# A change to a kernel

A Trainium2 kernel in Tile. Each change is traced through the code before it is run; then its result is given, and at the end why.

## The inputs

From the reference program:

~~~python
kernel_name = 'mk_conv_preact_d4_conv_nhwc192_1dd14b'
~~~

The reference program's inputs, by name, type and shape:

~~~text
x: float32 [8, 56, 56, 192]
L0_conv_p_w: float32 [576, 192]
L0_conv_p_b: float32 [576]
L0_conv_q_w: float32 [576, 192]
L0_conv_q_b: float32 [576]
L0_conv_v_w: float32 [576, 192]
L0_conv_v_b: float32 [576]
L0_conv_o_w: float32 [192, 576]
L0_conv_o_b: float32 [192]
L0_conv_slope: float32 [1, 576]
L0_conv_t1_w0: float32 [32, 1]
L0_conv_t1_b0: float32 [32]
L0_conv_t1_ws: float32 [3, 32, 32]
L0_conv_t1_bs: float32 [3, 32]
L0_conv_t1_wo: float32 [576, 32]
L0_conv_t1_bo: float32 [576]
L0_conv_t2_w0: float32 [32, 1]
L0_conv_t2_b0: float32 [32]
L0_conv_t2_ws: float32 [3, 32, 32]
L0_conv_t2_bs: float32 [3, 32]
L0_conv_t2_wo: float32 [576, 32]
L0_conv_t2_bo: float32 [576]
L1_conv_gamma: float32 [192]
L1_conv_beta: float32 [192]
L1_conv_w_qkv: float32 [192, 576]
L1_conv_b_qkv: float32 [576]
L1_conv_rel_table: float32 [169, 6]
L1_conv_w_proj: float32 [192, 192]
L1_conv_b_proj: float32 [192]
L1_conv_mask_matrix: float32 [64, 49, 49]
L2_conv_W_in: float32 [192, 384]
L2_conv_b_in: float32 [384]
L2_conv_conv_w: float32 [384, 1, 3, 3]
L2_conv_ln_g: float32 [384]
L2_conv_ln_b: float32 [384]
L2_conv_W_out: float32 [384, 192]
L2_conv_b_out: float32 [192]
L3_conv_dw_kernel: float32 [7, 7, 1, 192]
L3_conv_dw_bias: float32 [192]
L3_conv_ln_gamma: float32 [192]
L3_conv_ln_beta: float32 [192]
L3_conv_w0: float32 [192, 768]
L3_conv_b0: float32 [768]
L3_conv_w1: float32 [768, 192]
L3_conv_b1: float32 [192]
L3_conv_gamma: float32 [192]
~~~

## The kernel

This version passes the check below. Parts that the changes do not touch are left out, as marked.

~~~python
from contextlib import ExitStack
import numpy as np
import concourse.bass as bass
import concourse.tile as tile
from concourse import mybir
from concourse.masks import make_identity
from concourse._compat import with_exitstack
F32 = mybir.dt.float32
AF = mybir.ActivationFunctionType
ALU = mybir.AluOpType
AX = mybir.AxisListType
PSUM = bass.MemoryType.PSUM
DRAM = bass.MemoryType.DRAM
B, H, W, C = 8, 56, 56, 192
NT = H * W
HC = 96
TT = 392
NTT = NT // TT
D1 = 576
DCH = [(0, 128), (128, 128), (256, 128), (384, 128), (512, 64)]
NSUB = D1 // 64
PASSES = [((0, 1), (0, 1, 2, 3)), ((2, 3), (4, 5, 6, 7)), ((4,), (8,))]
DPERM = [128 * c + 32 * (s % 4) + i for cs, ss in PASSES[:2] for s in ss for c in cs for i in range(32)]
DPERM += range(512, D1)
HEADS, HD, WN = 6, 32, 49
PW, GW = 64 + WN, 4 * (64 + WN)
XR = 12 * GW + 64 - WN
CPERM = [6 * (q // 2) + 2 * j + q % 2 for j in range(3) for q in range(64)]
_CHANNELS = {
# ... lines 30 to 35 left out
IN_ORDER = {mybir.EngineType.PE, mybir.EngineType.Activation, mybir.EngineType.DVE}
C2 = 384
EXP = 768
NPAIR = H // 2
NB = NPAIR + 3
WS = 64
QR = 56 * 64
OP = 2 * WS
BAND = 4 * OP
BL = BAND + OP
CG = 16
# ... lines 47 to 50 left out
NH = NT // 2
NTH = NH // TT
PH = NPAIR // 2
_VECS = [
# ... lines 55 to 60 left out
VOFF = {}
NV = 0
# ... lines 63 to 65 left out
def _reversed(ap):
    dims = [list(d) for d in ap.ap]
    step, num = dims[-1]
    return bass.AP(ap.tensor, ap.offset + (num - 1) * step, dims[:-1] + [[-step, num]])
@with_exitstack
def kernel_body(ctx: ExitStack, tc: tile.TileContext, a: dict, out: bass.AP):
    nc = tc.nc
    nimg = a["x"].shape[0]
    const = ctx.enter_context(tc.tile_pool(name="const", bufs=1))
    dram = ctx.enter_context(tc.tile_pool(name="dram", bufs=1, space=DRAM))
    def load_halves(pool, src, name):
        t = pool.tile([128, 3, NH], F32, name=name)
        for s in range(2):
            nc.sync.dma_start(
                t[64 * s:64 * s + 64], src.rearrange("(j p) n -> p j n", p=64)[:, :, s * NH:(s + 1) * NH]
            )
        return t
    def resident(name, eng=nc.sync, pool=const):
        t = pool.tile(list(a[name].shape), F32, name=name + "_sb", bufs=1)
        eng.dma_start(t, a[name])
        return t
    vecs = resident("vecs")
    gmath = resident("gmath")
    def vec(name, i=0, rows=128):
        o = VOFF[name] + i
        return vecs[0:rows, o:o + 1]
    ident = const.tile([128, 128], F32, name="ident")
    make_identity(nc, ident)
    eps5 = const.tile([128, 1], F32, name="eps5")
    nc.gpsimd.memset(eps5, 1e-5)
    eps6 = const.tile([128, 1], F32, name="eps6")
    nc.gpsimd.memset(eps6, 1e-6)
    lsb = const.tile([128, 3], F32, name="lsb")
# ... lines 99 to 101 left out
    coef = [dram.tile([NSUB, 111, 64], F32, name=f"coef{i}") for i in range(2)]
    none = dram.tile([QR], F32, name="none")
    left, right = (dram.tile([(nimg * W + 64) * NSUB, QR], F32, name=n) for n in ("left", "right"))
    qv_row = lambda b, s: (b * NSUB + s) * W
    toep_row = lambda s: nimg * NSUB * W + 64 * s
    x1 = [dram.tile([C, NT], F32, name=f"x1_{b}") for b in range(nimg)]
    bmask = dram.tile([8, 128, 3 * 4 * 2 * WN], F32, name="bmask")
    wgd = dram.tile([128, 3, 3 * C], F32, name="wgd")
    zd = [dram.tile([OP, C, NB], F32, name=f"zd{b}") for b in range(nimg)]
    yd = [dram.tile([OP, C, NPAIR], F32, name=f"yd{b}") for b in range(nimg)]
    x2 = [dram.tile([C, NT], F32, name=f"x2_{b}") for b in range(nimg)]
    pd = [dram.tile([128, C2, P2], F32, name=f"pd{b}") for b in range(nimg)]
    md = [dram.tile([2 * W, C2, NPAIR], F32, name=f"md{b}") for b in range(nimg)]
    xd = [dram.tile([128, 3, NH], F32, name=f"xd{b}") for b in range(nimg)]
    def gn_piece(st, x, t):
        for j in range(3):
            nc.vector.bn_stats(st[:, j, t], x[:, j, bass.ts(t, TT)])
    def gn_aggregate(st, mv):
        nc.vector.bn_aggr(mv, st.rearrange("p j t s -> p (j t s)"))
    def gn_finish(mv, sc, sh, pool, psum, ptag):
        n = mv.shape[1]
        def over_groups(v, name):
            if ptag == "mm":
                ps = psum.tile([128, 512], F32, name=name, tag="mm", bufs=3)
            elif ptag == "y":
                ps = psum.tile([128, TT], F32, name=name, tag="y")
            elif ptag == "gn":
                ps = psum.tile([128, 3], F32, name=name, tag="gn", bufs=1)
            else:
                ps = psum.tile([128, 2, 512], F32, name=name, tag=ptag)[:, 0]
            nc.tensor.matmul(ps[:, 0:n], gmath, v, start=True, stop=True)
            return ps[:, 0:n]
        mean = pool.tile([128, n], F32, name="gh_mean")
        nc.vector.tensor_copy(mean, over_groups(mv[:, :, 0], "gh_m"))
        d = pool.tile([128, n], F32, name="gh_d")
# ... lines 137 to 143 left out
    def run(steps):
        for _ in steps:
            pass
    def ln_pieces(st, yl, ns):
        for n in ns:
            nc.vector.bn_stats(st[:, n], yl[:, :, n])
    def ln_var(st, nch, pool):
        P, _, n, _ = st.shape
        new = lambda name: pool.tile([P, 2, PH], F32, name=name)[:, :, 0:n]
        mean, d, var = new("ln_mean"), new("ln_d"), new("ln_var")
        nc.vector.tensor_tensor(mean, st[:, :, :, 1], st[:, :, :, 4], ALU.add)
        nc.vector.tensor_tensor(d, st[:, :, :, 1], st[:, :, :, 4], ALU.subtract)
        nc.vector.tensor_tensor(d, d, d, ALU.mult)
        nc.vector.tensor_tensor(var, st[:, :, :, 2], st[:, :, :, 5], ALU.add)
        nc.vector.tensor_scalar(var, var, 1.0 / nch, None, ALU.mult)
        nc.vector.scalar_tensor_tensor(var, d, 0.25, var, ALU.mult, ALU.add)
        return mean, var
    def ln_rows(mean, var, eps, pool):
        P, _, n = var.shape
        new = lambda name: pool.tile([P, 2, PH], F32, name=name)[:, :, 0:n]
        rs, mr = new("ln_rs"), new("ln_mr")
        nc.scalar.activation(rs, var, AF.Sqrt, bias=eps[0:P])
        nc.vector.reciprocal(rs, rs)
        nc.vector.scalar_tensor_tensor(mr, mean, -0.5, rs, ALU.mult, ALU.mult)
        return rs, mr
    def in_halves(st):
        return st.rearrange("p (s n) k -> p s n k", s=2)
    def toeplitz_rows(psum, pool, rows):
        pos = pool.tile([32, 111], F32, name="pos", bufs=1)
        nc.scalar.dma_start(pos, a["pos"])
        wsT = pool.tile([32, 2, 3, 32], F32, name="wsT", bufs=1)
        nc.scalar.dma_start(wsT, a["wsT"])
        woT = pool.tile([32, 2, D1], F32, name="woT", bufs=1)
        nc.scalar.dma_start(woT, a["woT"])
        so = VOFF["slope"]
        pw = pool.tile([128, 5, 56], F32, name="pw", bufs=1)
# ... lines 180 to 191 left out
        dec = pool.tile([128, 5, 111], F32, name="dec", bufs=1)
# ... lines 193 to 195 left out
        for i in range(2):
            m = f"m{i + 1}_"
            h = pool.tile([32, 111], F32, name=f"h{i}")
# ... lines 199 to 201 left out
        for l in range(3):
            yield
            for i in range(2):
                ps = psum.tile([128, 2, 512], F32, name="hps", tag="qv")
                nc.tensor.matmul(ps[0:32, 0, 0:111], wsT[:, i, l, :], hs[i], start=True, stop=True)
                hs[i] = pool.tile([32, 111], F32, name=f"h{i}")
# ... lines 208 to 210 left out
        cts = [pool.tile([111, D1], F32, name=f"ct{i}", bufs=1) for i in range(2)]
        for c, (d0, M) in enumerate(DCH):
            yield
            cos = []
            for i in range(2):
                ps = psum.tile([128, 2, 512], F32, name="aps", tag="qv")
                nc.tensor.matmul(ps[0:M, 0, 0:111], woT[:, i, d0:d0 + M], hs[i], start=True, stop=True)
                co = pool.tile([128, 111], F32, name=f"co{i}")
# ... lines 219 to 223 left out
            for i in range(2):
                ps = psum.tile([128, 2, 512], F32, name="cps0", tag="qv")
# ... lines 226 to 229 left out
        zero = pool.tile([128, QR // 128], F32, name="zero", bufs=1)
        nc.gpsimd.memset(zero, 0.0)
        nc.scalar.dma_start(none.rearrange("(p n) -> p n", p=128), zero)
        parts = [z[toep_row(0):].rearrange("(s k) n -> k s n", k=64) for z in (left, right)]
        def row(i, w0):
            nc.sync.dma_start(
                parts[i][w0], coef[i][:, 55 - w0:111 - w0].rearrange("s l d -> s (l d)")
            )
        def zeros(i, k):
            nc.sync.dma_start(parts[i][k], none.partition_broadcast(NSUB))
        rows += [lambda i=i, k=k: zeros(i, k) for i in range(2) for k in range(W, 64)]
        rows += [lambda i=i, w0=w0: row(i, w0) for i in range(2) for w0 in range(W)]
    def build_bias_mask(psum, pool, masks):
        rev = pool.tile([WN, WN], F32, name="rev", bufs=1)
        nc.gpsimd.dma_start(rev, a["rev49"])
        raw = pool.tile([WN, HEADS, WN], F32, name="raw", bufs=1)
        tab = a["rel"]
        for i in range(7):
            for h in range(HEADS):
                nc.gpsimd.dma_start(
                    raw[7 * i:7 * i + 7, h].rearrange("p (i j) -> p i j", i=7),
                    bass.AP(tab.tensor, tab.offset + 13 * i + 169 * h, [[1, 7], [13, 7], [1, 7]]),
                )
        yield
        bt = pool.tile([128, HEADS, WN], F32, name="bt", bufs=1)
        nc.vector.memset(bt, 0.0)
        bp = psum.tile([128, 2, 512], F32, name="bp", tag="qv")[0:WN, 0, 0:HEADS * WN]
        nc.tensor.matmul(bp, rev, raw.rearrange("p h m -> p (h m)"), start=True, stop=True)
        for r in range(2):
            nc.vector.tensor_copy(bt[64 * r:64 * r + WN].rearrange("p h m -> p (h m)"), bp)
        mask = a["mask"].rearrange("(g q r) n m -> g r n q m", q=4, r=2)
        mks = []
        def load(g):
            mk = pool.tile([128, 4, WN], F32, name="mk")
            nc.gpsimd.memset(mk, 0.0)
            for r in range(2):
                nc.gpsimd.dma_start(mk[64 * r:64 * r + WN], mask[g, r])
            mks.append(mk)
        def add(g):
            bm = pool.tile([128, 3, 2, 2, 2, WN], F32, name="bmt", bufs=1)
            for h in range(HEADS):
                nc.vector.tensor_tensor(
                    bm[:, h % 3, h // 3], mks[g].rearrange("p (z y) m -> p y z m", z=2),
                    bt[:, h:h + 1].unsqueeze(1).to_broadcast([128, 2, 2, WN]), ALU.add,
                )
            nc.gpsimd.dma_start(bmask[g], bm.rearrange("p a b y z m -> p (a b y z m)"))
        load(0)
        masks += [lambda g=g: (load(g + 1) if g < 7 else None, add(g)) for g in range(8)]
    def layer0_load(b, pool):
        x = pool.tile([128, 3, NH], F32, name="x0")
        nc.gpsimd.dma_start(x, a["x"][b])
        return x
    def layer0_in(b, x, pool, psum):
        sc, sh = scsh[:, 0, b:b + 1], scsh[:, 1, b:b + 1]
        st = pool.tile([128, 3, NTH, 6], F32, name="gh_st")
        for t in range(NTH):
            for j in range(3):
                nc.vector.bn_stats(st[:, j, t], x[:, j, bass.ts(t, TT)])
                yield
        mv = pool.tile([128, 2], F32, name="gh_mv")
# ... lines 290 to 292 left out
        of = [psum.tile([128, 2, 512], F32, name=n, tag="qv")[:, 0, 0:1] for n in ("gh_m", )]
        nc.tensor.matmul(of[0], gmath, mv[:, 0:1], start=True, stop=True)
        mean, d = (pool.tile([128, 1], F32, name=n) for n in ("gh_mean", "gh_d"))
# ... lines 296 to 301 left out
        of.append(psum.tile([128, 2, 512], F32, name="gh_v", tag="qv")[:, 0, 0:1])
# ... lines 303 to 307 left out
        for t in range(NTH):
            xs = x[:, :, bass.ts(t, TT)]
            (nc.gpsimd if b else nc.vector).tensor_scalar(xs, xs, sc, sh, ALU.mult, ALU.add)
            if t < 2:
                yield
    def layer0_qv(b, x, pool, psum, w_qv, b_qv, between):
        lv, rv = (
            z[qv_row(b, 0):qv_row(b, 0) + NSUB * W].rearrange("(s h) (w d) -> s h w d", h=W, d=64) for z in (left, right)
        )
        later = []
        def multiply(i, s0, s1, acts):
            n = 64 * (s1 - s0)
            for s in range(2):
                eng = (nc.vector, nc.gpsimd)[s]
                eng.tensor_tensor(acts[s][:, 0, 0:n], acts[s][:, 0, 0:n], acts[s][:, 1, 0:n], ALU.mult)
            for s in range(2):
                h0 = H // 2 * s + 2 * i
                qv = acts[s][:, 0, 0:n].rearrange("t (s d) -> t s d", d=64)
                nc.sync.dma_start(lv[s0:s1, h0:h0 + 2].rearrange("s h w d -> (h w) s d"), qv)
                for r in range(2):
                    nc.sync.dma_start(rv[s0:s1, :, h0 + r].rearrange("s w d -> w s d"), qv[r * W:(r + 1) * W])
        for i in range(PH):
            for at, (s0, s1) in enumerate(((0, 5), (5, NSUB))):
                n = 64 * (s1 - s0)
                ps = [psum.tile([2 * W, 2, 512], F32, name=f"qv{s}", tag="qv") for s in range(2)]
                for which in range(2):
                    for j in range(3):
                        for s in range(2):
                            nc.tensor.matmul(
                                ps[s][:, which, 0:n], x[64 * s:64 * s + 64, j, bass.ts(i, 2 * W)],
                                w_qv[64 * s:64 * s + 64, j, which, 64 * s0:64 * s1], start=(j == 0), stop=(j == 2),
                            )
                acts = [pool.tile([2 * W, 2, 320], F32, name="act", bufs=14) for _ in range(2)]
                for s in range(2):
                    nc.vector.tensor_tensor(
                        acts[s][:, :, 0:n], ps[s][:, :, 0:n], b_qv[:, :, 64 * s0:64 * s1], ALU.add
                    )
                for s in range(2):
                    nc.scalar.activation(acts[s][:, :, 0:n], acts[s][:, :, 0:n], AF.Silu)
                for step in later:
                    step()
                later = [lambda now=(i, s0, s1, acts): multiply(*now)]
                for step in between[2 * i + at]:
                    step()
        later[0]()
    def layer0_block(b, s, raws):
        raw = [raws.tile([128, QR], F32, name=n) for n in ("lt", "rt")]
        rows_qv, rows_t = qv_row(b, s), toep_row(s)
        for t, z, even, odd in ((raw[0], left, rows_t, rows_qv), (raw[1], right, rows_qv, rows_t)):
            one = z[even:even + 64]
            nc.sync.dma_start(
                t, bass.AP(one.tensor, one.offset, [[QR, 64], [(odd - even) * QR, 2], [1, QR]]),
            )
        return raw
    def layer0_operand(copy, raw, name, bufs, d0, nu, pool):
        c = pool.tile([128, 2, 8, W], F32, name=name, bufs=bufs)
        copy(c[:, 0:nu], raw.rearrange("p (w u d) -> p u d w", u=nu, d=64 // nu)[:, :, d0:d0 + 8])
        return c
    def layer0_products(op, nu, lc, rc):
        for i in range(8):
            for u in range(nu):
                nc.tensor.matmul(op[64 * u:64 * u + W, i, :], lc[:, u, i], rc[:, u, i], start=True, stop=True)
    def layer0_gate(g, chunks, o, x, xn, pool, psum, w_p, w_o):
        for t in range(NTH):
            ts = bass.ts(t, TT)
            gated = []
            for u, c in enumerate(chunks):
                d0, M = DCH[c]
                ps = psum.tile([128, 2, 512], F32, name="pj", bufs=1)
# ... lines 377 to 382 left out
                pp = pool.tile([128, 2, TT], F32, name=f"pp{u}", bufs=1)
                nc.scalar.activation(pp[0:M], ps[0:M, :, 0:TT], AF.Silu, bias=vec("p_b", c, M))
                ot = psum.tile([128, 2, 512], F32, name="ot", bufs=1)
# ... lines 386 to 395 left out
            for j in range(3):
                y = psum.tile([128, TT], F32, name="y")
# ... lines 398 to 409 left out
    def layer0_gate_last(c, o, x, xn, st, pool, psum, w_p, w_o):
        d0, M = DCH[c]
        for t in range(0, NTH, 2):
            ps = psum.tile([128, 2, 512], F32, name="pj", bufs=1)
            for j in range(3):
                for s in range(2):
                    for u in range(2):
                        nc.tensor.matmul(
                            ps[64 * u:64 * u + 64, s, 0:TT], w_p[64 * s:64 * s + 64, j, d0:d0 + M],
                            xn[64 * s:64 * s + 64, j, bass.ts(t + u, TT)], start=(j == 0), stop=(j == 2),
                        )
            pp = pool.tile([128, 2, TT], F32, name="pp0", bufs=1)
            nc.scalar.activation(pp, ps[:, :, 0:TT], AF.Silu, bias=vec("p_b", c))
            ot = psum.tile([128, 2, 512], F32, name="ot", bufs=1)
# ... lines 424 to 430 left out
            for j in range(3):
                if j == 0:
                    ys = [psum.tile([128, TT], F32, name="y") for _ in range(2)]
                else:
                    both = psum.tile([128, 2, 512], F32, name="yl", tag=("pj", "ot")[j - 1], bufs=1)
# ... lines 436 to 442 left out
                if j == 0:
                    for u in range(2):
                        xs = x[:, j, bass.ts(t + u, TT)]
                        nc.vector.tensor_tensor(xs, xs, ys[u], ALU.add)
                else:
# ... lines 448 to 452 left out
    def layer0_mix(pool, raws, psum, ops, w_p, w_o, loaded):
        def load(b):
            x = pool.tile([128, 3, NH], F32, name="x0")
            nc.sync.dma_start(x, a["x"][b])
            return x
        def normed(b, x):
            xn = pool.tile([128, 3, NH], F32, name="xn0", bufs=1)
            nc.vector.tensor_scalar(xn, x, scsh[:, 0, b:b + 1], scsh[:, 1, b:b + 1], ALU.mult, ALU.add)
            return xn
        def store(b, x):
            for s in range(2):
                nc.sync.dma_start(
                    x1[b].rearrange("(j p) n -> p j n", p=64)[:, :, s * NH:(s + 1) * NH], x[64 * s:64 * s + 64]
                )
# ... lines 467 to 473 left out
        def right_operand():
            i = len(rcs)
            if i < len(todo):
                b, s, d0, nu = todo[i]
                blocks.append(layer0_block(b, s, raws) if d0 == 0 else blocks[-1])
                rcs.append(layer0_operand(copies[i % 2], blocks[i][1], "rc", 3, d0, nu, pool))
        def left_operand():
            i = len(lcs)
            if i < len(todo):
                lcs.append(layer0_operand(nc.gpsimd.tensor_copy, blocks[i][0], "lc", 2, *todo[i][2:], pool))
# ... lines 484 to 487 left out
        for b in range(nimg):
            for g, (chunks, subs) in enumerate(PASSES):
# ... lines 490 to 492 left out
                def between():
                    done[0] += 1
                    while done[1] * groups < left_over * done[0]:
                        next(gate, None)
                        done[1] += 1
                o = pool.tile([120, H, 128], F32, name="o")
                if not x:
                    x.append(load(0))
                for at in range(0, 64 // nu * len(subs), 8):
                    right_operand()
                    layer0_products(ops[n % 2], nu, lcs[n], rcs[n])
                    left_operand()
                    part = 64 * (nu - 1) + W
                    if g < 2:
                        copies[n % 2](o[0:part, :, at:at + 8], ops[n % 2][0:part].rearrange("p d h -> p h d"))
                    else:
                        two = o[0:part, 0:H // 2].rearrange("p (q i) (u d) -> p q u i d", i=7, u=2)
                        copies[n % 2](
                            two[:, :, :, :, at:at + 8],
                            ops[n % 2][0:part].rearrange("p d (q u i) -> p q u i d", u=2, i=7),
                        )
# ... lines 514 to 527 left out
                if g == 2:
                    st = pool.tile([128, 3, NTH, 6], F32, name="gh_st")
# ... lines 530 to 538 left out
    def layer1_weights(pool, psum):
        w_qkv = resident("w_qkv", nc.gpsimd, pool)
        w_proj = resident("w_proj", nc.gpsimd, pool)
        ones2 = pool.tile([128, 128], F32, name="ones2", bufs=1)
# ... lines 543 to 546 left out
        bv = pool.tile([HC, 2], F32, name="bv", bufs=1)
        for which, t in ((0, bq), (2, bv)):
            ps = psum.tile([128, 2, 512], F32, name="bias", tag="qv")[:, 0]
# ... lines 550 to 559 left out
        ps = psum.tile([128, 2, 512], F32, name="bias", tag="qv")[:, 0]
# ... lines 561 to 572 left out
        for which in range(3):
            yield
            cs = slice(which * C, (which + 1) * C)
            ps = psum.tile([128, 2, 512], F32, name="wmean", tag="qv")[:, 0, 0:C]
# ... lines 577 to 581 left out
        nc.gpsimd.dma_start(wgd, w_qkv)
    def rolled(dram_image, tile_image, g, store, queues=(nc.sync,)):
        d = dram_image.rearrange("(j p) (h w) -> p j h w", p=64, w=W)
        g0 = 7 * g
        for s, rows in ((0, ((g0, g0 + 7),)), (1, ((21, 25), (25, 28)) if g == 3 else ((g0, g0 + 7),))):
            for h0, h1 in rows:
                r0 = (28 * s + h0 + 3) % H
                sb, dr = tile_image[64 * s:64 * s + 64, :, h0:h1], d[:, :, r0:r0 + h1 - h0]
                eng = queues[s % len(queues)]
                eng.dma_start(dr, sb) if store else eng.dma_start(sb, dr)
    def layer1_image(pool):
        return pool.tile([128, 3, H // 2, W], F32, name="x1")
    def in_slots(xr, at):
        v = xr[:, at:at + GW]
        dims = [list(d) for d in v.ap]
        return bass.AP(v.tensor, v.offset, [dims[0], [PW, 4], [64, 2], [1, WN]])
    def in_pairs(z):
        return z.rearrange("p (k z t) -> p k z t", z=2, t=WN)
    def layer1_norm(b, x, pool, psum, consts, first=False):
        ones32, sel = consts[4:]
        xr = pool.tile([128, XR], F32, name="xr")
# ... lines 603 to 606 left out
        rs = pool.tile([128, TT], F32, name="rs1", bufs=1)
        msq = pool.tile([128, TT], F32, name="msq", bufs=1)
# ... lines 609 to 628 left out
        def squares(g, sq):
            for z in range(2):
                src = blocks[:, g].rearrange("p c (k n) -> p c k n", n=PW)[:, :, :, 64 * z:64 * z + WN]
                nc.scalar.activation(
                    sq[:, z].rearrange("p c (k t) -> p c k t", t=WN), src, AF.Square
                )
                yield
        def finish(rows):
            nc.vector.tensor_scalar(rs[rows], rs[rows], 0.0, 1e-5, ALU.max, ALU.add)
            yield
            nc.scalar.activation(rs[rows], rs[rows], AF.Sqrt)
            yield
            nc.vector.reciprocal(rs[rows], rs[rows])
            yield
        def scaled(g):
            bp = psum.tile([128, 512], F32, name="rstd", tag="mm", bufs=3)[:, 0:TT]
            nc.tensor.matmul(bp, sel[32 * g:32 * g + 32], rs[32 * g:32 * g + 32], start=True, stop=True)
            for z in range(2):
                xs = blocks[:, g].rearrange("p c (k n) -> p c k n", n=PW)[:, :, :, 64 * z:64 * z + WN]
                by = bp[:, 4 * WN * z:4 * WN * (z + 1)].rearrange("p (k t) -> p k t", t=WN)
                by = by.unsqueeze(1).to_broadcast([128, 3, 4, WN])
                nc.vector.tensor_tensor(xs, xs, by, ALU.mult)
        for g0, n in ((0, 1), (1, 1), (2, 2)) if first else ((0, 2), (2, 2)):
            sqs = []
            for g in range(g0, g0 + n):
                yield from windows(g)
                sqs.append(pool.tile([128, 2, 3, 4 * WN], F32, name="sq", bufs=2))
                yield from squares(g, sqs[-1])
            ps = psum.tile([128, 512], F32, name="stat", tag="mm", bufs=3)
# ... lines 658 to 687 left out
    def layer1_scores(g, xr, pool, psum, S, es, consts):
        wg, bq = consts[0:2]
        qk = [pool.tile([HC, 2, 2, TT], F32, name=f"qk{s}", bufs=1) for s in range(2)]
        v = [pool.tile([128, 4, C], F32, name=f"v{s}") for s in range(2)]
        def project(which, m):
            ps = [psum.tile([128, 512], F32, name="qk_ps", tag="mm", bufs=3)[0:HC, 0:TT] for s in range(2)]
# ... lines 694 to 707 left out
        def values(k0):
            ps = [psum.tile([128, 512], F32, name="v_ps", tag="mm", bufs=3)[:, 0:2 * C] for s in range(2)]
# ... lines 710 to 724 left out
        def scores(s):
            bm = pool.tile([128, 24, WN], F32, name="bm")
            nc.sync.dma_start(bm.rearrange("p a b -> p (a b)"), bmask[4 * s + g])
            for y, hh, r, p, z in np.ndindex(2, 2, 3, 2, 2):
                at = WN * (2 * (2 * y + p) + z)
                nc.tensor.matmul(
                    S[64 * p:64 * p + WN, 8 * r + 4 * hh + 2 * y + z, 0:WN],
                    qk[s][32 * r:32 * r + 32, 0, hh, at:at + WN], qk[s][32 * r:32 * r + 32, 1, hh, at:at + WN],
                    start=True, stop=True,
                )
            ev = es[g % 2][s][:, :, 0:WN]
            nc.vector.tensor_tensor(ev, S[:, :, 0:WN], bm, ALU.add)
            mx = pool.tile([128, 24], F32, name="mx")
            nc.vector.tensor_reduce(mx, ev, AX.X, ALU.max)
            nc.gpsimd.tensor_tensor(ev, ev, mx.unsqueeze(2).to_broadcast([128, 24, WN]), ALU.subtract)
        def exponents(s):
            ev = es[g % 2][s][:, :, 0:WN]
            nc.scalar.activation(ev, ev, AF.Exp)
        def shares(s):
            ev = es[g % 2][s][:, :, 0:WN]
            sm = pool.tile([128, 24], F32, name="sm")
            nc.vector.tensor_reduce(sm, ev, AX.X, ALU.add)
            nc.vector.reciprocal(sm, sm)
            nc.gpsimd.tensor_tensor(ev, ev, sm.unsqueeze(2).to_broadcast([128, 24, WN]), ALU.mult)
        each = lambda f: [lambda s=s: f(s) for s in range(2)]
        return v, dict(
            Q=[lambda which=which, m=m: project(which, m) for which in range(2) for m in range(2)],
            V=[lambda k0=k0: values(k0) for k0 in (0, 2)], E=each(scores),
        ), dict(X=each(exponents), Y=each(shares))
    def layer1_mix(g, x, v, pool, psum, es, consts, st):
        w_proj, bpr = consts[2:4]
        ets = [pool.tile([128, 12, 128], F32, name="et") for _ in range(2)]
        oa = [pool.tile([HC, 2, TT], F32, name=f"oa{s}", bufs=1) for s in range(2)]
        def turn(s, i):
            e, et = es[g % 2][s], ets[s]
            tp = psum.tile([128, 512], F32, name="et_ps", tag="et", bufs=2)
            for k in range(4):
                at = 8 * i + 2 * k
                nc.tensor.transpose(
                    tp[:, 128 * k:128 * k + 128], e[:, at:at + 2].rearrange("p a b -> p (a b)"), ident
                )
            dst = et[:, 4 * i:4 * i + 4].rearrange("p a b -> p (a b)")
# ... lines 767 to 770 left out
        def mix(s):
            et = ets[s]
            po = [psum.tile([128, 512], F32, name="po", tag="et", bufs=2)[0:HC, 0:TT] for _ in range(2)]
# ... lines 774 to 788 left out
        def project(j):
            ps = psum.tile([128, 512], F32, name="pr", tag="mm", bufs=3)[:, 0:TT]
# ... lines 791 to 801 left out
        def statistics(j):
            nc.vector.bn_stats(st[:, j, g], x[:, j, 7 * g:7 * g + 7].rearrange("p h w -> p (h w)"))
        return dict(
            T=[lambda s=s, i=i: turn(s, i) for s in range(2) for i in range(3)],
            P=[lambda s=s: mix(s) for s in range(2)], R=[lambda j=j: project(j) for j in range(3)],
        ), [lambda j=j: statistics(j) for j in range(3)]
    def layer2_image(b, xpool, queue):
        x = xpool.tile([128, 3, R2, W], F32, name="x2")
        nc.gpsimd.memset(x[0:64, :, 0], 0.0)
        nc.gpsimd.memset(x[64:128, :, R2 - 3:R2], 0.0)
        src = x2[b].rearrange("(j p) (h w) -> p j h w", p=64, w=W)
        queue.dma_start(x[0:64, :, 1:R2], src[:, :, 0:R2 - 1])
        queue.dma_start(x[64:128, :, 0:R2 - 3], src[:, :, R2 - 1:H])
        return x
    def layer2_scale(b, x, pool):
        sc, sh = scsh2[:, 0, b:b + 1], scsh2[:, 1, b:b + 1]
        xn = pool.tile([128, 3, R2, 64], F32, name="xn2")
        nc.gpsimd.memset(xn[:, :, :, W:64], 0.0)
        tc.keep_in_program_order(nc.vector.tensor_scalar(xn[:, :, :, 0:W], x, sc, sh, ALU.mult, ALU.add))
        nc.gpsimd.memset(xn[0:64, :, 0, 0:W], 0.0)
        nc.gpsimd.memset(xn[64:128, :, R2 - 3:R2, 0:W], 0.0)
        return xn
    def layer2_in(b, xn, pool, psum, w_in, b_in, halfway):
        pt = pool.tile([128, C2, P2], F32, name="pt")
        nh = R2 // 2
        for i in range(nh):
            ns = 2 if i + nh < P2 else 1
            ps = psum.tile([128, 2, 512], F32, name="pin")
# ... lines 830 to 836 left out
            dims = [list(z) for z in pt.ap]
            dst = bass.AP(pt.tensor, pt.offset + i, [dims[0], [nh, ns], [P2, C2]])
            nc.vector.tensor_tensor(dst, ps[:, 0:ns, 0:C2], b_in[:, v, 0:ns], ALU.add)
            if i == nh // 2:
                halfway()
        n = CG2 if b + 1 == nimg else 0
        if n:
            nc.sync.dma_start(pd[b][:, 0:n], pt[:, 0:n])
        nc.sync.dma_start(pd[b][:, n:C2], pt[:, n:C2])
    def layer2_mix(first):
        band = a["band2"]
        with ExitStack() as st:
            pool = st.enter_context(tc.tile_pool(reuse_waits="tile", name="mx", bufs=2))
            psum = st.enter_context(tc.tile_pool(reuse_waits="tile", name="mxp", bufs=2, space=PSUM))
            ema = resident("ema", nc.gpsimd, pool)
            NG = nimg * NPAIR
            dec = pool.tile([128, CG2 * nimg, NPAIR], F32, name="dec2", bufs=1)
# ... lines 854 to 856 left out
            def load(g):
                cs = slice(g * CG2, (g + 1) * CG2)
                wt = pool.tile([128, CG2, 256], F32, name="wt2")
                src = bass.AP(band.tensor, band.offset + g * CG2 * BL2, [[1, 128], [BL2, CG2], [1, 256]])
                n, queues = (CG2, (nc.sync,)) if g else (4, (nc.sync, nc.gpsimd, nc.scalar))
                nc.sync.dma_start(wt[:, 0:n], src[:, 0:n])
                zc = pool.tile([128, nimg, CG2, P2], F32, name="zc2")
                for b in range(nimg):
                    queues[b % len(queues)].dma_start(zc[:, b], pd[b][:, cs])
                if n < CG2:
                    nc.sync.dma_start(wt[:, n:CG2], src[:, n:CG2])
                return wt, zc
            def front(c4, wt, zc):
                ps = psum.tile([128, 2, 512], F32, name="cv2")
# ... lines 871 to 877 left out
                loc, rows, sums = (
                    pool.tile([128, 4 * NG], F32, name=z, bufs=n) for z, n in (("loc", 6), ("rows", 3), ("sums", 6))
# ... lines 880 to 894 left out
            def back(c4, yc, loc, sums):
                ps = psum.tile([2 * W, 2, 512], F32, name="mx2")
# ... lines 897 to 911 left out
            for g in range(n + 1):
                if g + 1 < n:
                    loaded.append(load(g + 1))
                yc = pool.tile([2 * W, nimg, CG2, NPAIR], F32, name="yc2") if g else None
# ... lines 916 to 926 left out
    def layer2_load(b, pool):
        ml = pool.tile([2 * W, C2, NPAIR], F32, name="ml", bufs=1)
        nc.sync.dma_start(ml, md[b])
        return ml
    def layer2_scaled(k, s, ml, rs, mr, n, pool):
        yt = pool.tile([2 * W, 4, C2], F32, name="yt2")
        for i in range(min(4, PH - 4 * k)):
            z, scale, shift = ml[:, :, PH * s + 4 * k + i], rs[:, s, n + i:n + i + 1], mr[:, s, n + i:n + i + 1]
            if i % 2 == 0:
                nc.vector.tensor_scalar(yt[:, i], z, scale, shift, ALU.mult, ALU.add)
            else:
                nc.scalar.activation(yt[:, i], z, AF.Identity, bias=shift, scale=scale)
        return yt
    def layer2_turned(k, s, yt, y, psum):
        nn = min(4, PH - 4 * k)
        for m in range(3):
            tp = psum.tile([128, 4, 2 * W], F32, name="tp2")
            for i in range(nn):
                nc.tensor.transpose(tp[:, i], yt[:, i, 128 * m:128 * m + 128], ident[0:2 * W, 0:2 * W])
            nc.scalar.activation(
                y[:, m, s, 0:2 * W * nn], tp[:, 0:nn].rearrange("p i n -> p (i n)"), AF.Identity,
                bias=vec("be2", m), scale=vec("g2", m),
            )
    def layer2_out(k, j, y, x, psum, w_out):
        n0 = 4 * k
        nt = 2 * W * min(4, PH - n0)
        ps = psum.tile([128, 512], F32, name="po2")
        for m in range(3):
            for s in range(2):
                nc.tensor.matmul(
                    ps[64 * s:64 * s + 64, 0:nt], w_out[:, m, 64 * j:64 * j + 64], y[:, m, s, 0:nt],
                    start=(m == 0), stop=(m == 2),
                )
        xs = x[:, j, 2 * W * n0:2 * W * n0 + nt]
        nc.vector.scalar_tensor_tensor(xs, ps[:, 0:nt], vec("b_out", j), xs, ALU.add, ALU.add)
    def layer3_in(b, x, zp, pool, psum):
        sc = pool.tile([128, 1], F32, name="sc3")
        sh = pool.tile([128, 1], F32, name="sh3")
        st = pool.tile([128, 3, NTH, 6], F32, name="gh_st")
        mv = pool.tile([128, 1, 2], F32, name="gh_mv")
# ... lines 967 to 981 left out
        for j in range(3):
            zt = pool.tile([OP, 64, NB], F32, name="zt")
            nc.gpsimd.memset(zt[:, :, 0:1], 0.0)
            nc.gpsimd.memset(zt[:, :, NB - 1:NB], 0.0)
            for m0 in range(0, PH + 1, 4):
                yield
                tp = psum.tile([OP, 4, 2, 64], F32, name="zps")
# ... lines 989 to 1002 left out
    def convolve(first, dwb):
        band = a["band"]
        with ExitStack() as st:
            pool = st.enter_context(tc.tile_pool(reuse_waits="tile", name="cv", bufs=2))
            psum = st.enter_context(tc.tile_pool(reuse_waits="tile", name="cvp", bufs=3, space=PSUM))
            for g in range(C // CG):
                cs = slice(g * CG, g * CG + CG)
                wt = pool.tile([OP, CG, BAND], F32, name="wt")
# ... lines 1011 to 1013 left out
                zc = pool.tile([OP, nimg, CG, NB], F32, name="zc")
# ... lines 1015 to 1018 left out
                yc = pool.tile([OP, nimg, CG, NPAIR], F32, name="yc")
                for c4 in range(0, CG, 4):
                    ps = psum.tile([OP, 2, 512], F32, name="cps")
# ... lines 1022 to 1041 left out
    def layer3_load(b, pool):
        yl = pool.tile([OP, C, NPAIR], F32, name="yl")
        nc.sync.dma_start(yl, yd[b])
        return yl
    def add_bias(y, dwb):
        nc.gpsimd.tensor_tensor(y, y, dwb.unsqueeze(2).to_broadcast(list(y.shape)), ALU.add)
    def layer3_image(b, pool):
        x = pool.tile([128, 3, NH], F32, name="x3")
        nc.sync.dma_start(x, xd[b])
        return x
    def layer3_norm(yl, pool, psum, dwb):
        y = pool.tile([128, 3, NH], F32, name="y3")
        yield y
        st = pool.tile([OP, NPAIR, 6], F32, name="ln_st")
# ... lines 1056 to 1065 left out
        def scaled(i0):
            yt = pool.tile([OP, 4, 3, 2, 64], F32, name="yt3")
            for i in range(min(4, PH - i0)):
                for s in range(2):
                    k = i if first else i0 + i
                    nc.vector.tensor_scalar(
                        yt[:, i, :, s], yl[:, :, PH * s + i0 + i].rearrange("p (j c) -> p j c", j=3),
                        rs[:, s, k:k + 1], mr[:, s, k:k + 1], ALU.mult, ALU.add,
                    )
            return yt
        ready = None
        for i0 in range(0, PH + 4, 4):
# ... lines 1078 to 1084 left out
            if ready is not None:
                i1 = i0 - 4
                ni = min(4, PH - i1)
                for j in range(3):
                    tp = psum.tile([128, 4, OP], F32, name="tp3")
# ... lines 1090 to 1102 left out
    def layer3_out(b, y, x, pool, psum, between):
        for t in range(NTH):
            ts = bass.ts(t, TT)
            hid = pool.tile([128, 6, 2, TT], F32, name="hid")
            for m in range(6):
                ps = psum.tile([128, 2, 512], F32, name="ph")
# ... lines 1109 to 1117 left out
            for j in range(3):
                ps = psum.tile([128, TT], F32, name="po3")
# ... lines 1120 to 1125 left out
                z = pool.tile([128, TT], F32, name="z3")
# ... lines 1127 to 1134 left out
    scsh, scsh1, scsh2 = (const.tile([128, 2, nimg], F32, name=n) for n in ("scsh", "scsh1", "scsh2"))
    mv1, mv2 = (const.tile([128, nimg, 2], F32, name=n) for n in ("mv1", "mv2"))
    bq, bpr = (const.tile([p, n], F32, name=z) for p, n, z in ((HC, 2, "bq"), (128, 3, "bpr")))
    raws = ExitStack()
    blocks = raws.enter_context(tc.tile_pool(reuse_waits="tile", name="raws", bufs=2, side="right"))
    with ExitStack() as st:
        pool = st.enter_context(tc.tile_pool(reuse_waits="tile", name="qv", bufs=2))
        psum = st.enter_context(tc.tile_pool(reuse_waits="tile", name="qvp", bufs=4, space=PSUM))
        w_qv = resident("w_qv", nc.scalar, pool)
        b_qv = pool.tile([2 * W, 2, D1], F32, name="b_qv", bufs=1)
        nc.scalar.dma_start(b_qv.rearrange("p a d -> p (a d)"), a["b_qv"].partition_broadcast(2 * W))
        tz = st.enter_context(tc.tile_pool(reuse_waits="tile", name="tz", bufs=2))
# ... lines 1147 to 1156 left out
        def pop(todo, n=1):
            for _ in range(min(n, len(todo))):
                todo.pop(0)()
# ... lines 1160 to 1183 left out
    with ExitStack() as st:
        pool = st.enter_context(tc.tile_pool(reuse_waits="tile", name="mix", bufs=2))
        psum = st.enter_context(tc.tile_pool(reuse_waits="tile", name="mixp", bufs=2, space=PSUM))
        w_p = resident("w_p", nc.gpsimd, pool)
        w_o = resident("w_o", nc.gpsimd, pool)
        ops = [psum.tile([128, 8, H], F32, name=f"op{k}", bufs=1) for k in range(2)]
# ... lines 1190 to 1192 left out
        def loaded():
            raws.close()
            xpool = images.enter_context(tc.tile_pool(reuse_waits="tile", name="l1x", bufs=3, side="right"))
            x.append(xpool)
            for _ in range(-nimg % 3):
                xpool.tile([128, 3, H // 2, W], F32, name="x1")
            x.append(layer1_image(xpool))
            for g in range(4):
                rolled(x1[0], x[-1], g, False, (nc.sync, nc.gpsimd))
        layer0_mix(pool, blocks, psum, ops, w_p, w_o, loaded)
    with ExitStack() as st:
        pool = st.enter_context(tc.tile_pool(reuse_waits="tile", name="l1", bufs=2))
        psum = st.enter_context(tc.tile_pool(reuse_waits="tile", name="l1p", bufs=1, space=PSUM))
        wg = pool.tile([128, 3, 3 * C], F32, name="wg", bufs=1)
        nc.scalar.dma_start(wg, wgd)
        w_proj = resident("w_proj", nc.scalar, pool)
        ones32 = pool.tile([128, 32], F32, name="ones32", bufs=1)
        sel = pool.tile([128, 128], F32, name="sel", bufs=1)
# ... lines 1211 to 1218 left out
        S = psum.tile([128, 24, 64], F32, name="S")
        es = [[pool.tile([128, 24, 64], F32, name=f"e{k}{s}", bufs=1) for s in range(2)] for k in range(2)]
# ... lines 1221 to 1241 left out
        for b in range(nimg):
            gn.append(pool.tile([128, 3, NTH, 6], F32, name="gh_st"))
# ... lines 1244 to 1277 left out
    with ExitStack() as st:
        xpool = st.enter_context(tc.tile_pool(reuse_waits="tile", name="l2x", bufs=2, side="right"))
        pool = st.enter_context(tc.tile_pool(reuse_waits="tile", name="l2i", bufs=2))
        psum = st.enter_context(tc.tile_pool(reuse_waits="tile", name="l2ip", bufs=4, space=PSUM))
# ... lines 1282 to 1288 left out
            def halfway():
                if b + 1 < nimg:
                    xn.append(layer2_scale(b + 1, x[b + 1], pool))
# ... lines 1292 to 1294 left out
    with ExitStack() as st:
        mpool = st.enter_context(tc.tile_pool(reuse_waits="tile", name="l2m", bufs=1, side="right"))
        ml = [mpool.tile([2 * W, C2, NPAIR], F32, name="ml")]
        layer2_mix(ml[0])
        pool = st.enter_context(tc.tile_pool(reuse_waits="tile", name="l2o", bufs=2))
        psum = st.enter_context(tc.tile_pool(reuse_waits="tile", name="l2op", bufs=2, space=PSUM))
        w_out = resident("w_out", nc.gpsimd, pool)
        zp = pool.tile([128, 3, H // 2 + 2, WS], F32, name="zp", bufs=1)
# ... lines 1303 to 1307 left out
        stat = lambda: pool.tile([2 * W, NPAIR, 6], F32, name="ln_st")
        rows, own, steps, ready, y = [None], stat(), iter(()), None, None
        def scaled(b, k, s):
            if b:
                return layer2_scaled(k, s, ml[b], *rows[0], 4 * k, pool)
            if s == 0:
                ns = slice(4 * k, min(4 * k + 4, PH))
                ln_pieces(own, ml[0], [PH * r + n for r in range(2) for n in range(ns.start, ns.stop)])
                rows[0] = ln_rows(*ln_var(in_halves(own)[:, :, ns], C2, pool), eps5, pool)
            return layer2_scaled(k, s, ml[0], *rows[0], 0, pool)
        groups = [(b, k) for b in range(nimg) for k in range(4)]
        for n in range(-1, len(groups)):
# ... lines 1320 to 1327 left out
            y_next = pool.tile([128, 3, 2, 8 * W], F32, name="y2") if after else None
# ... lines 1329 to 1350 left out
    with ExitStack() as st:
        lpool = st.enter_context(tc.tile_pool(reuse_waits="tile", name="l3y", bufs=2, side="right"))
        dwb = lpool.tile([OP, C], F32, name="dwb", bufs=1)
        nc.gpsimd.dma_start(dwb, a["dw_b"].partition_broadcast(OP))
        yl = [lpool.tile([OP, C, NPAIR], F32, name="yl")]
        convolve(yl[0], dwb)
        pool = st.enter_context(tc.tile_pool(reuse_waits="tile", name="l3o", bufs=2))
        psum = st.enter_context(tc.tile_pool(reuse_waits="tile", name="l3op", bufs=2, space=PSUM))
# ... lines 1359 to 1367 left out
        def between():
            next(own, None)
            next(steps, None)
# ... lines 1371 to 1379 left out
def _lay_out(inp):
# ... lines 1381 to 1383 left out
    def cols(v, p, n):
        o = np.zeros((128, n), np.float32)
        v = np.concatenate([v, np.zeros(p * n - v.size, np.float32)])
        o[:p] = v.reshape(n, p).T
        return o
    def both(v):
        return np.tile(v.reshape(3, 64).T, (2, 1))
# ... lines 1391 to 1413 left out
    at = 127 - (64 * np.arange(2)[:, None] + np.arange(W))
# ... lines 1415 to 1431 left out
    twice = lambda w: np.tile(w.reshape((3, 64) + w.shape[1:]).swapaxes(0, 1), (2,) + (1,) * w.ndim)
# ... lines 1433 to 1452 left out
def kernel(**inputs):
# ... lines 1454 to 1458 left out
    for name, v in laid.items():
        arrays[f"in_{name}_dram"] = v
        args[name] = nc.dram_tensor(f"in_{name}_dram", v.shape, F32, kind="ExternalInput").ap()
    out = nc.dram_tensor("out_0_dram", (B, C, NT), F32, kind="ExternalOutput").ap()
# ... lines 1463 to 1468 left out
~~~

## The check

Each version is built for the chip and then run in the instruction-level simulator with its race detector on. The run must end, and the outputs must be finite and agree with the reference within bounds. A version can fail by a data race, a semaphore race, a deadlock, NaN or inf, wrong values, a read of memory that it has not written, or a refusal by the build. The simulator fills memory that was never written with NaN and refuses most reads of bytes that still belong to an earlier tile. Tile gives a tile its slot at its first write; tiles of one tag take their slots in the order in which the code first writes them, while other ready work may be reordered; a deadlock over slots is found when the kernel is built. The race detector takes semaphore waits and drains, with what follows from them, as order. Queue order serves between TensorE's matmuls and transposes, except in the row-tile case below; on another engine it does not order a compute instruction's write after an earlier compute instruction's read, whatever the distance. It also counts as data races, when nothing orders them, two engines on one PSUM bank and 32-partition quadrant, reads included; two matmuls from different row tiles of one tiling mode into one bank and quadrant; and two Pool instructions in which different Q7 cores both read or both write the same 16 partitions, the cores being counted from each operand's start partition. A wait on an engine's compute instruction covers its earlier compute instructions. Most reads of SBUF or PSUM bytes last written under another tensor's name are refused, padding included.

## Change 1, to the kernel above

~~~diff
--- before.py
+++ after.py
@@ -19,6 +19,7 @@
 D1 = 576
 DCH = [(0, 128), (128, 128), (256, 128), (384, 128), (512, 64)]
 NSUB = D1 // 64
+KEPT = (NSUB + 1) // 2
 PASSES = [((0, 1), (0, 1, 2, 3)), ((2, 3), (4, 5, 6, 7)), ((4,), (8,))]
 DPERM = [128 * c + 32 * (s % 4) + i for cs, ss in PASSES[:2] for s in ss for c in cs for i in range(32)]
 DPERM += range(512, D1)
@@ -101,9 +102,13 @@
     )
     coef = [dram.tile([NSUB, 111, 64], F32, name=f"coef{i}") for i in range(2)]
     none = dram.tile([QR], F32, name="none")
-    left, right = (dram.tile([(nimg * W + 64) * NSUB, QR], F32, name=n) for n in ("left", "right"))
+    left, right = (
+        dram.tile([nimg * W * k + 64 * NSUB, QR], F32, name=n) for n, k in (("left", NSUB), ("right", KEPT))
+    )
     qv_row = lambda b, s: (b * NSUB + s) * W
+    kept_row = lambda b, s: (b * KEPT + s // 2) * W
     toep_row = lambda s: nimg * NSUB * W + 64 * s
+    kept_toep_row = lambda s: nimg * KEPT * W + 64 * s
     x1 = [dram.tile([C, NT], F32, name=f"x1_{b}") for b in range(nimg)]
     bmask = dram.tile([8, 128, 3 * 4 * 2 * WN], F32, name="bmask")
     wgd = dram.tile([128, 3, 3 * C], F32, name="wgd")
@@ -230,7 +235,7 @@
         zero = pool.tile([128, QR // 128], F32, name="zero", bufs=1)
         nc.gpsimd.memset(zero, 0.0)
         nc.scalar.dma_start(none.rearrange("(p n) -> p n", p=128), zero)
-        parts = [z[toep_row(0):].rearrange("(s k) n -> k s n", k=64) for z in (left, right)]
+        parts = [z[at:].rearrange("(s k) n -> k s n", k=64) for z, at in ((left, toep_row(0)), (right, kept_toep_row(0)))]
         def row(i, w0):
             nc.sync.dma_start(
                 parts[i][w0], coef[i][:, 55 - w0:111 - w0].rearrange("s l d -> s (l d)")
@@ -312,7 +317,8 @@
                 yield
     def layer0_qv(b, x, pool, psum, w_qv, b_qv, between):
         lv, rv = (
-            z[qv_row(b, 0):qv_row(b, 0) + NSUB * W].rearrange("(s h) (w d) -> s h w d", h=W, d=64) for z in (left, right)
+            z[at:at + n * W].rearrange("(s h) (w d) -> s h w d", h=W, d=64)
+            for z, at, n in ((left, qv_row(b, 0), NSUB), (right, kept_row(b, 0), KEPT))
         )
         later = []
         def multiply(i, s0, s1, acts):
@@ -324,8 +330,12 @@
                 h0 = H // 2 * s + 2 * i
                 qv = acts[s][:, 0, 0:n].rearrange("t (s d) -> t s d", d=64)
                 nc.sync.dma_start(lv[s0:s1, h0:h0 + 2].rearrange("s h w d -> (h w) s d"), qv)
+                kept = range(s0 + s0 % 2, s1, 2)
                 for r in range(2):
-                    nc.sync.dma_start(rv[s0:s1, :, h0 + r].rearrange("s w d -> w s d"), qv[r * W:(r + 1) * W])
+                    nc.sync.dma_start(
+                        rv[kept[0] // 2:kept[-1] // 2 + 1, :, h0 + r].rearrange("s w d -> w s d"),
+                        qv[r * W:(r + 1) * W, kept[0] - s0:kept[-1] + 1 - s0:2],
+                    )
         for i in range(PH):
             for at, (s0, s1) in enumerate(((0, 5), (5, NSUB))):
                 n = 64 * (s1 - s0)
@@ -352,11 +362,20 @@
         later[0]()
     def layer0_block(b, s, raws):
         raw = [raws.tile([128, QR], F32, name=n) for n in ("lt", "rt")]
-        rows_qv, rows_t = qv_row(b, s), toep_row(s)
-        for t, z, even, odd in ((raw[0], left, rows_t, rows_qv), (raw[1], right, rows_qv, rows_t)):
+        rows_qv, rows_t = qv_row(b, s), kept_toep_row(s)
+        for t, z, even, odd in (
+            (raw[0], left, toep_row(s), rows_qv), (raw[1], right, kept_row(b, s), rows_t)
+        )[0:2 - s % 2]:
             one = z[even:even + 64]
             nc.sync.dma_start(
                 t, bass.AP(one.tensor, one.offset, [[QR, 64], [(odd - even) * QR, 2], [1, QR]]),
+            )
+        if s % 2:
+            one = left[rows_qv:rows_qv + W]
+            nc.sync.dma_start(raw[1][1:128:2], right[rows_t:rows_t + 64])
+            nc.sync.dma_start(
+                raw[1][0:128:2].rearrange("w (h d) -> w h d", d=64),
+                bass.AP(one.tensor, one.offset, [[64, 64], [QR, H], [1, 64]]),
             )
         return raw
     def layer0_operand(copy, raw, name, bufs, d0, nu, pool):
~~~

### Trace

1. Hunks, in order.
 - `KEPT = (NSUB + 1) // 2`: NSUB = 576 // 64 = 9, so KEPT = 5.
 - `left`, `right`: row counts become `nimg * W * k + 64 * NSUB`, with k = 9 or 5. New helpers `kept_row` and `kept_toep_row`.
 - `toeplitz_rows`: `parts` starts at `toep_row(0)` in `left` and at `kept_toep_row(0)` in `right`.
 - `layer0_qv`: `rv` is a view of 5 groups per image, and `multiply` stores only even s into `right`.
 - `layer0_block`: for odd s the tile `rt` comes from two DMAs, one from `right` (odd partitions) and one from `left` (even partitions). No PSUM bank, compute instruction or pool tag changes.

2. DRAM sizes with nimg = 8. `left` has 8·56·9 + 576 = 4608 rows; before it had (448 + 64)·9 = 4608, the same. `right` has 8·56·5 + 576 = 2816 rows. `kept_toep_row(0)` = 2240, leaving 576 = 9·64 rows, so the split `"(s k) n -> k s n"` with k=64 yields s = 9. The highest `kept_row` is (7·5 + 4)·56 = 2184, and 2184 + 56 = 2240, where the Toeplitz part begins. The regions do not overlap.

3. Are the moved Toeplitz rows all written? `zeros(i, k)` covers k = 56..63 and `row(i, w0)` covers 0..55, each for all nine s through `parts[i]`. Both loops go through `parts`, so rows 2240..2815 of `right` are covered as queued. The lines that pop the `rows` list are left out and the diff does not alter them.

4. `rv` construction. For `right`, `z[at:at + n * W]` with n = 5 is 280 rows, split as s=5, h=56; columns 3584 = 56·64. The `n` and `at` are local to the generator, so the later `n` inside `multiply` is not disturbed. `lv` is the old view.

5. `multiply`, first group (0,5): `kept` = range(0, 5, 2) = 0, 2, 4. Destination `rv[0:3, :, h0 + r]` rearranged is [56, 3, 64]. Source `qv[r*56:(r+1)*56, 0:5:2]` is indices 0, 2, 4: [56, 3, 64]. Second group (5,9): `kept` = range(6, 9, 2) = 6, 8. Destination 3:5; source index 1:4:2 = 1, 3, which are s = 6, 8. n = 256 there, so s has 4 entries and index 3 is the last. Shapes and meaning agree in both. Over i = 0..13, s = 0, 1 and r = 0, 1, h runs over 28s + 2i + r = 0..55, so each kept row gets all 56 column blocks.

6. Legality of those stores: the SBUF side takes partitions from dim 0 (56 consecutive), with the kept subblocks as an element step of 128 inside the row. The last dim is contiguous, 64 floats. The Trainium skill's DMA page requires later dims to stay inside the partition's row: 4·64 + 63 = 319 < 320, which they do.

7. Even s in `layer0_block`: the slice `[0:2 - s % 2]` keeps both entries. `rt`: even = `kept_row(b, s)`, odd = `kept_toep_row(s)`. For b=0, s=4: even = 112, odd = 2240 + 256 = 2496, step 2384·QR. Partition 2w holds row 112 + w and partition 2w+1 holds row 2496 + w, the old layout. Sixty-four rows are read from a 56-row group, so w = 56..63 spill into group s=6, into the next image, or, for b=7, s=8, into rows 2240..2247. All of these are written, finite rows. `lt` uses `toep_row(s)` and `rows_qv`, as before.

8. Does the spill change the product? On partition 2w, w ≥ 56, `lt` holds Toeplitz row w of `left`, which is zero by `zeros`. The spilled value of `rt` is multiplied by zero and is finite. On 2w+1 it is the other way round: `rt` holds the zero rows of `right`. The sum is untouched.

9. Odd s: the slice keeps only `lt`. Then `raw[1][1:128:2]` is 64 partitions 1, 3, ..., 127, and `right[rows_t:rows_t + 64]` is [64, 3584], with `rows_t` = `kept_toep_row(s)`. Same values as before, zeros at k ≥ 56 included.

10. Even partitions for odd s: destination `[64, 56, 64]` (w, h, d). Source `[[64, 64], [QR, H], [1, 64]]` from row `rows_qv` of `left`: element (w, h, d) is row rows_qv + h, column 64w + d. `lv[s0:s1, h0:h0 + 2]` put pixel (h, w) exactly there. Formerly `right` held at row w, column 64h + d the same pixel. So for w < 56 the transposition is reproduced: w=0, h=55 gives left row +55, columns 0..63; w=55, h=0 gives row +0, columns 3520..3583.

11. What of w = 56..63? Column 64·56 = 3584 rolls into row h+1. The largest offset is 63·64 + 55·3584 + 63 = 201215, inside row 56 (200704..204287). Row +56 is group s+1, which exists because odd s ≤ 7. It is written by `lv` in the same image. Finite, in bounds, and multiplied by zero rows as in step 8.

12. Is `rt` written in full? Even partitions receive 56·64 = 3584 columns and odd ones 3584, so all 128 rows are covered under the one tile name before `layer0_operand` reads. The two DMAs touch disjoint partitions, so their lack of order on the `nc.sync` queue costs nothing; Tile derives the consumer's wait from its access history, covering both writers. Slot order for `lt` then `rt` is the same, since the odd case still writes `lt` first.

13. DMA rules for the stepped destination: only dim 0 steps partitions (by 2), and the later dims stay in the row. The rule that dim 0 step exactly one row is stated for compute engines, and this is a DMA. A source may name an element more than once. Descriptors: 64·56 = 3584 runs of 256 B over the engines, far below the skill's limit of 65,535 per engine.

14. RAW on `left`: the new read depends on the `lv` stores of the image. The DRAM tile is reached through `one.tensor`, the same form as the old block loads, so Tile's tracking applies to a handmade pattern in both. The new pattern has overlapping dims; the tracker's treatment of them is not printed. Another hidden place is the rest of `layer0_mix`, which sees `layer0_block` only by its returned pair; that pair is still `raw`.

15. Space: no SBUF or PSUM tile was added, and DRAM shrinks. For odd s one DMA becomes two on the same queue, with no added semaphore by hand.

16. Weighing: indices, shapes, coverage and the zero padding all work out. The riskiest new access is the transposed read of `left` with w up to 63; it is closed by `[[64, 64], [QR, H], [1, 64]]` staying in row rows_qv + 56 and by the zero rows from `zeros`. What remains is how dependency tracking treats the overlapping source pattern. The forecast is a pass.

Verdict before the run: it passes the check (chance of passing: 87 in 100).

### Result

The version passed the check. It also gave the right result on a Trainium2 chip.

## Why change 1 passed

A near version produced NaN or inf:

~~~text
NonfiniteError: right_79 has 28672 nan elements, 6.25%
~~~

From that version to this one (the hunks that bear on the fault; 2 others are left out):

~~~diff
--- before.py
+++ after.py
@@ -102,7 +103,11 @@
     coef = [dram.tile([NSUB, 111, 64], F32, name=f"coef{i}") for i in range(2)]
     none = dram.tile([QR], F32, name="none")
-    left, right = (dram.tile([(nimg * W + 64) * NSUB, QR], F32, name=n) for n in ("left", "right"))
+    left, right = (
+        dram.tile([nimg * W * k + 64 * NSUB, QR], F32, name=n) for n, k in (("left", NSUB), ("right", KEPT))
+    )
     qv_row = lambda b, s: (b * NSUB + s) * W
+    kept_row = lambda b, s: (b * KEPT + s // 2) * W
     toep_row = lambda s: nimg * NSUB * W + 64 * s
+    kept_toep_row = lambda s: nimg * KEPT * W + 64 * s
     x1 = [dram.tile([C, NT], F32, name=f"x1_{b}") for b in range(nimg)]
     bmask = dram.tile([8, 128, 3 * 4 * 2 * WN], F32, name="bmask")
@@ -313,5 +318,6 @@
     def layer0_qv(b, x, pool, psum, w_qv, b_qv, between):
         lv, rv = (
-            z[qv_row(b, 0):qv_row(b, 0) + NSUB * W].rearrange("(s h) (w d) -> s h w d", h=W, d=64) for z in (left, right)
+            z[at:at + n * W].rearrange("(s h) (w d) -> s h w d", h=W, d=64)
+            for z, at, n in ((left, qv_row(b, 0), NSUB), (right, kept_row(b, 0), KEPT))
         )
         later = []
@@ -328,5 +334,5 @@
                 for r in range(2):
                     nc.sync.dma_start(
-                        rv[kept[0]:kept[-1] + 1:2, :, h0 + r].rearrange("s w d -> w s d"),
+                        rv[kept[0] // 2:kept[-1] // 2 + 1, :, h0 + r].rearrange("s w d -> w s d"),
                         qv[r * W:(r + 1) * W, kept[0] - s0:kept[-1] + 1 - s0:2],
                     )
@@ -357,6 +363,8 @@
     def layer0_block(b, s, raws):
         raw = [raws.tile([128, QR], F32, name=n) for n in ("lt", "rt")]
-        rows_qv, rows_t = qv_row(b, s), toep_row(s)
-        for t, z, even, odd in ((raw[0], left, rows_t, rows_qv), (raw[1], right, rows_qv, rows_t))[0:2 - s % 2]:
+        rows_qv, rows_t = qv_row(b, s), kept_toep_row(s)
+        for t, z, even, odd in (
+            (raw[0], left, toep_row(s), rows_qv), (raw[1], right, kept_row(b, s), rows_t)
+        )[0:2 - s % 2]:
             one = z[even:even + 64]
             nc.sync.dma_start(
~~~

The easiest place to break is the even-s read of `right`. `one = z[even:even + 64]` takes 64 rows from a group that holds only 56, so rows 56 to 63 come from whatever follows.

The near version kept nine groups per image and stored only even ones, through `rv[kept[0]:kept[-1] + 1:2, ...]`. For s = 0, 2, 4 and 6 the spill fell in an odd group that nothing wrote. Eight rows of 3584 are 28672 elements, and of the 128 rows of one load that is 6.25%, exactly the message's figures. The zero Toeplitz rows opposite do not help: the message names `right`, the tensor that the load reads, so the NaN is reported before any product. The rule comes from the check's text: never-written memory is NaN.

Here `kept_row` packs the groups, `(b * KEPT + s // 2) * W`, and the store uses `kept[0] // 2:kept[-1] // 2 + 1`. The spill then lands in the next kept group, in the next image's first group, or, for b = 7 and s = 8, in rows 2240 to 2247, the first Toeplitz rows. All are finite and meet zero rows in `left`. For odd s the transposed read of `left` spills at most into row `rows_qv + 56`, in group s + 1, which `lv` writes.

The trace in hindsight. Steps 7 and 8 decided it: "All of these are written, finite rows", joined with the zero partner rows. Step 11 does the same for the transposed read. Recounted: 2816 rows, `kept_toep_row(0)` 2240, highest kept row 2184, step 2384·QR and largest offset 201215 all hold. Step 7's spill into the next image, and step 3's popping of `rows`, rest on left-out lines for when the writes happen. Step 14 left the tracking of the overlapping source pattern open; the passing run, with its race detector, settles that for this kernel in the simulator, and the chip gave the right result.

To carry over. When a change stops storing some groups of a buffer, check every fixed-size load that reads past a group's end: the rows it spills into must still be written, since the NaN in them is reported at the load, whatever factor they would meet later.
